# A change to a kernel

A Trainium2 kernel in raw Bass. Each change is traced through the code before it is run; then its result is given, and at the end why.

## The inputs

From the reference program:

~~~python
kernel_name = 'mk_pixart_seq_d1_seqx_r4_915f68'
~~~

The reference program's inputs, by name, type and shape:

~~~text
x: float32 [4, 512, 256]
cond_1024: float32 [4, 256]
ctx_768: float32 [4, 512, 192]
L0_xcond_ln1_w: float32 [256]
L0_xcond_ln1_b: float32 [256]
L0_xcond_g1_w: float32 [256, 256]
L0_xcond_g1_b: float32 [256]
L0_xcond_b1_w: float32 [256, 256]
L0_xcond_b1_b: float32 [256]
L0_xcond_ln2_w: float32 [256]
L0_xcond_ln2_b: float32 [256]
L0_xcond_g2_w: float32 [256, 256]
L0_xcond_g2_b: float32 [256]
L0_xcond_b2_w: float32 [256, 256]
L0_xcond_b2_b: float32 [256]
L0_xcond_sa_wq: float32 [256, 1024]
L0_xcond_sa_wkv: float32 [256, 2048]
L0_xcond_sa_wo: float32 [1024, 256]
L0_xcond_sa_bo: float32 [256]
L0_xcond_ca_lnc_w: float32 [192]
L0_xcond_ca_lnc_b: float32 [192]
L0_xcond_ca_wq: float32 [256, 1024]
L0_xcond_ca_wkv: float32 [192, 2048]
L0_xcond_ca_wo: float32 [1024, 256]
L0_xcond_ca_bo: float32 [256]
L0_xcond_ff_w1: float32 [256, 1024]
L0_xcond_ff_b1: float32 [1024]
L0_xcond_ff_w2: float32 [1024, 256]
L0_xcond_ff_b2: float32 [256]
~~~

## The kernel

This version passes the check below.

~~~python
import concourse.bass as bass
from concourse import mybir
from contextlib import ExitStack
F32 = mybir.dt.float32
F32R = mybir.dt.float32r
ALU = mybir.AluOpType
ACT = mybir.ActivationFunctionType
AX = mybir.AxisListType
NB = 4
N = 512
TT = N // 128
D = 256
KT = D // 128
DC = 192
CK = DC // KT
DH = 64
H = 16
NP = H // 2
FF = 4 * D
FT = FF // 128
EPS = 1e-5
QKV = 3 * 128
WQKV = KT * QKV
WPACK = WQKV + D
PAIRS = 2 * NP * NB
QUADS = PAIRS // 2
FIRST = -4
JOBS = 2 * QUADS
SCALE = DH ** -0.5
LOADS = (5, 7)
def build(nc, x_d, ctx_d, pack_d, cond_d, ada_d, cols_d, ctxln_d, rows_d, w1_d, w2_d, rope_d, out_d):
    stack = ExitStack()
    with stack:
        attention_only = ExitStack()
        def sb(name, shape, dt=F32, where=stack):
            return where.enter_context(nc.sbuf_tensor(name, shape, dt))
        def sem(name):
            return stack.enter_context(nc.semaphore(name))
        x = sb("x", [128, NB, TT, D])
        xn_hi = sb("xn_hi", [128, NB, KT, N], F32R)
        xn_lo = sb("xn_lo", [128, NB, KT, N], F32R)
        ident = sb("ident", [128, 128])
        zero = sb("zero", [128, 1])
        cols = sb("cols", [128, 8 * KT + FT])
        cond = sb("cond", [128, KT, NB])
        ada_scale = sb("ada_scale", [128, 2, KT, NB])
        ada_shift = sb("ada_shift", [128, 2, KT, NB])
        ada_g1 = sb("ada_g1", [128, 2, KT, NB])
        ada_gb = sb("ada_gb", [128, 2, KT, NB])
        bias_rows = sb("bias_rows", [128, 3, D])
        stats = sb("stats", [128, TT, 6])
        mean_var = sb("mean_var", [128, TT, 2])
        rstd = sb("rstd", [128, TT])
        var_eps = sb("var_eps", [128, TT])
        newton = sb("newton", [128, TT])
        centre = sb("centre", [128, TT])
        z = sb("z", [128, TT, D])
        def asb(name, shape, dt=F32):
            return sb(name, shape, dt, attention_only)
        ctx_hi = asb("ctx_hi", [128, NB, KT, N], F32R)
        ctx_lo = asb("ctx_lo", [128, NB, KT, N], F32R)
        w_raw = asb("w_raw", [128, 4, 2 * D])
        tmp = asb("tmp", [128, 2, 2, N])
        lo = asb("lo", [128, 4, 2, N], F32R)
        hi = asb("hi", [128, 2, 2, N], F32R)
        w_hi = asb("w_hi", [128, 4, 2 * D], F32R)
        w_lo = asb("w_lo", [128, 4, 2 * D], F32R)
        rope = asb("rope", [128, 2, N])
        eo = asb("eo", [128, 2, N])
        v = asb("v", [128, 2, TT, D])
        probs = asb("probs", [128, TT, 2, N])
        acc = asb("acc", [128, 2, 2, N])
        neg_max = asb("neg_max", [128, 2, 2, TT])
        max_rows = asb("max_rows", [128, N], F32R)
        pick = asb("pick", [128, 128], F32R)
        ones = asb("ones", [128, DH])
        av = asb("av", [128, N])
        inv = asb("inv", [128, N])
        o_hi = asb("o_hi", [128, 2, N], F32R)
        o_lo = asb("o_lo", [128, 2, N], F32R)
        ctx_in = asb("ctx_in", [128, TT, DC])
        ctx_ln = asb("ctx_ln", [CK, 2, KT])
        attention_only.close()
        w1_hi = sb("w1_hi", [128, KT, FF], F32R)
        w1_lo = sb("w1_lo", [128, KT, FF], F32R)
        w2_hi = sb("w2_hi", [128, FT, D], F32R)
        w2_lo = sb("w2_lo", [128, FT, D], F32R)
        w1_raw = sb("w1_raw", [128, KT, FF])
        w2_raw = sb("w2_raw", [128, FT, D])
        hid = sb("hid", [128, 4, N])
        hid_hi = sb("hid_hi", [128, 4, N], F32R)
        hid_lo = sb("hid_lo", [128, 4, N], F32R)
        ada_w = probs[:, 0:2, :, :].rearrange("p m k d -> p (m k d)")\
            .rearrange("p (m k d) -> p m k d", m=4, k=KT)
        rope_rows = acc[:, 0, 0, 0:2 * TT * 32].rearrange("p (s t f) -> p s t f", s=2, t=TT)
        y = z.rearrange("p t d -> p (t d)").rearrange("p (r n) -> p r n", r=2)
        raw_qk = lo.bitcast(F32)
        ps = stack.enter_context(nc.psum_tensor("ps", [128, 8, N], F32))
        def sum_ps(g):
            return ps[:, 6 if g == PAIRS - 1 else 0, :]
        av_ps = ps[:, 1, :]
        job_ps = (ps[:, 3, :], ps[:, 4, :])
        side_ps = (ps[:, 5, :], ps[:, 6, :])
        last_ps = (ps[:, 7, :], ps[:, 6, :])
        def ln_ps(n, r):
            return ps[:, (6 if n >= LAST - 1 else 1, 7)[r], :]
        def score_ps(i):
            return ps[:, 2 * (i % 2):2 * (i % 2) + 2, :]
        def peak_ps(i):
            return ps[:, 4 + 2 * (i % 2):6 + 2 * (i % 2), :]
        ada_in = sem("ada_in")
        ada2_in = sem("ada2_in")
        cols_in = sem("cols_in")
        rope_in = sem("rope_in")
        rows_in = sem("rows_in")
        x_in = [sem(f"x_in{b}") for b in range(NB)]
        ctx_loaded = sem("ctx_loaded")
        const_ready = sem("const_ready")
        ada_mm = sem("ada_mm")
        ada_step = sem("ada_step")
        rope_wide = sem("rope_wide")
        rope_turned = sem("rope_turned")
        rope_kept = sem("rope_kept")
        ln_step = sem("ln_step")
        ln_guess = sem("ln_guess")
        ln_newton = sem("ln_newton")
        ln_rows = sem("ln_rows")
        ln_turned = sem("ln_turned")
        ln_scaled = sem("ln_scaled")
        ln_split = sem("ln_split")
        biased = sem("biased")
        w_loaded = sem("w_loaded")
        w_high = sem("w_high")
        w_split = sem("w_split")
        projected = sem("projected")
        roped = sem("roped")
        rotated = sem("rotated")
        landed = sem("landed")
        qk_high = sem("qk_high")
        qk_low = sem("qk_low")
        peaked = sem("peaked")
        maxed = sem("maxed")
        max_landed = sem("max_landed")
        v_projected = sem("v_projected")
        v_kept = sem("v_kept")
        scored = sem("scored")
        exped = sem("exped")
        added = sem("added")
        averaged = sem("averaged")
        av_kept = sem("av_kept")
        summed = sem("summed")
        logged = sem("logged")
        guessed = sem("guessed")
        corrected = sem("corrected")
        inverted = sem("inverted")
        o_ready = sem("o_ready")
        o_high = sem("o_high")
        o_low = sem("o_low")
        o_projected = sem("o_projected")
        o_added = sem("o_added")
        ffw_loaded = sem("ffw_loaded")
        ffw2_loaded = sem("ffw2_loaded")
        ffw_high = sem("ffw_high")
        ffw_split = sem("ffw_split")
        hid_mm = sem("hid_mm")
        hid_ready = sem("hid_ready")
        hid_rounded = sem("hid_rounded")
        hid_split = sem("hid_split")
        y_step = sem("y_step")
        y_added = sem("y_added")
        stored = sem("stored")
        X, C = 0, 1
        order = [(X, b, 0) for b in range(NB)]
        order += [(C, b, 0) for b in range(NB)]
        order += [(X, b, 0) for b in range(NB)]
        order += [(X, b, 1) for b in range(NB)]
        LAST = len(order) - 1
        def norm_of(kind, sublayer, b):
            return NB + b if kind == C else (b, 2 * NB + b, 3 * NB + b)[sublayer]
        norm_at = {n: (2 * n - 5, 2 * n - 5, 2 * n - 5, True) for n in range(1, NB)}
        for b in range(NB):
            norm_at[norm_of(C, 0, b)] = (5 + 4 * b, 6 + 4 * b, 7 + 4 * b, False)
            p = QUADS - 5 + 2 * b
            norm_at[norm_of(X, 1, b)] = (p, p, p, True)
        norm_at[norm_of(X, 2, 0)] = (PAIRS - 5, PAIRS - 4, PAIRS - 3, False)
        norm_at[norm_of(X, 2, 1)] = (PAIRS - 3, PAIRS - 2, PAIRS - 1, False)
        norm_at[norm_of(X, 2, 2)] = (PAIRS - 1, None, None, False)
        stats_in = {at[0]: n for n, at in norm_at.items()}
        rows_in_period = {at[1]: n for n, at in norm_at.items()}
        turned_in = {at[2]: n for n, at in norm_at.items()}
        low_in = {at[2] + 1: n for n, at in norm_at.items() if at[2]}
        STATS = 2 * TT + 1
        STEPS = 6
        ADA_STEPS = 4 * KT
        split_in = {8 * w + dp: (w + 1, m) for w in range(NP - 1) for m, dp in enumerate((3, 4, 6, 9))}
        def source(n):
            kind, b, _ = order[n]
            return (x[:, b, :, :], 128) if kind == X else (ctx_in[:, :, :], CK)
        def quad(u):
            w, b = divmod(u, NB)
            return w, b, w // (NP // 2)
        def is_pair(g):
            return 0 <= g < PAIRS
        def is_quad(u):
            return 0 <= u < QUADS
        def is_job(j):
            return 0 <= j < JOBS
        def loads_until(w):
            return 16 * sum(LOADS[i // (NP // 2)] for i in range(w + 1))
        def refine_rstd(eng, n):
            eng.wait_ge(ln_guess, 2 * n + 2)
            eng.tensor_tensor(newton[:, :], rstd[:, :], rstd[:, :], ALU.mult).then_inc(ln_newton, 1)
            eng.wait_ge(ln_newton, STEPS * n + 1)
            eng.tensor_tensor(newton[:, :], newton[:, :], var_eps[:, :], ALU.mult).then_inc(ln_newton, 1)
            eng.wait_ge(ln_newton, STEPS * n + 2)
            eng.tensor_scalar(newton[:, :], newton[:, :], -0.5, 1.5, ALU.mult, ALU.add).then_inc(ln_newton, 1)
            eng.wait_ge(ln_newton, STEPS * n + 3)
            eng.tensor_tensor(rstd[:, :], newton[:, :], rstd[:, :], ALU.mult).then_inc(ln_newton, 1)
            eng.wait_ge(ln_newton, STEPS * n + 4)
            eng.tensor_tensor(newton[:, :], mean_var[:, :, 0], rstd[:, :], ALU.mult).then_inc(ln_newton, 1)
            eng.wait_ge(ln_newton, STEPS * n + 5)
            eng.tensor_scalar(centre[:, :], newton[:, :], -1.0, None, ALU.mult).then_inc(ln_newton, 1)
        def norm_split(eng, n, r):
            kind, b, _ = order[n]
            rows = source(n)[1]
            high, low = (xn_hi, xn_lo) if kind == X else (ctx_hi, ctx_lo)
            eng.wait_ge(ln_scaled, 2 * n + r + 1)
            eng.tensor_tensor(low[0:rows, b, r, :], y[0:rows, r, :], high[0:rows, b, r, :], ALU.subtract)\
               .then_inc(ln_split, 1)
        block = stack.enter_context(nc.Block())
        @block.sync
        def _(sp):
            def load_weights(w):
                raw = w_raw.rearrange("p m (k a c) -> p m k a c", k=KT, a=2)
                for a in range(2):
                    pack = pack_d[2 * w + a]
                    if w < NP // 2:
                        for kt in range(KT):
                            sp.dma_start(raw[:, 0:3, kt, a, :],
                                         pack[:, kt * QKV:(kt + 1) * QKV].rearrange("p (m c) -> p m c", m=3))\
                              .then_inc(w_loaded, 16)
                    else:
                        sp.dma_start(raw[:, 0, :, a, :], pack[:, 0:KT * 128].rearrange("p (k c) -> p k c", k=KT))\
                          .then_inc(w_loaded, 16)
                        for kt in range(KT):
                            at = KT * 128 + kt * 256
                            sp.dma_start(raw[0:CK, 1:3, kt, a, :],
                                         pack[0:CK, at:at + 256].rearrange("p (m c) -> p m c", m=2))\
                              .then_inc(w_loaded, 16)
                sp.dma_start(w_raw[:, 3, :].rearrange("p (a c) -> p a c", a=2),
                             pack_d[2 * w:2 * w + 2, :, WQKV:WPACK].rearrange("a p c -> p a c"))\
                  .then_inc(w_loaded, 16)
            def load_ctx(b):
                sp.dma_start(ctx_in[:, :, :], ctx_d[b].rearrange("(t p) d -> p t d", p=128)).then_inc(ctx_loaded, 16)
            def land(j):
                u, k = divmod(j, 2)
                sp.wait_ge(rotated, 2 * j + 1)
                for a in range(2):
                    g = 2 * u + a
                    if g >= 4:
                        sp.wait_ge(scored, 4 * (g - 4) + 4)
                    for e in range(2):
                        if a == 0 and e == 1:
                            sp.wait_ge(rotated, 2 * j + 2)
                        for h in range(2):
                            rows = DH * h + 32 * e
                            at = 32 * (2 * a + h)
                            sp.dma_start(raw_qk[rows:rows + 32, g % 4, k, :], eo[at:at + 32, e, :])\
                              .then_inc(landed, 16)
            def land_max(g):
                sp.wait_ge(maxed, 4 * g + 4)
                if g == 0:
                    sp.wait_ge(const_ready, 6)
                else:
                    sp.wait_ge(scored, 4 * (g - 1) + 4)
                for h in range(2):
                    sp.dma_start(max_rows[DH * h:DH * h + 1, :].bitcast(F32), neg_max[:, g % 2, h, :])\
                      .then_inc(max_landed, 16)
            sp.dma_start(x[:, 0, :, :], x_d[0].rearrange("(t p) d -> p t d", p=128)).then_inc(x_in[0], 16)
            load_weights(0)
            for b in range(1, NB):
                sp.dma_start(x[:, b, :, :], x_d[b].rearrange("(t p) d -> p t d", p=128)).then_inc(x_in[b], 16)
            load_ctx(0)
            for p in range(FIRST, PAIRS):
                if is_pair(p + 1):
                    land_max(p + 1)
                if is_job(p + 4):
                    land(p + 4)
                if p % 8 == 1 and p // 8 < NP - 1:
                    w = p // 8
                    sp.wait_ge(w_split, 4 * w + 4)
                    load_weights(w + 1)
                n = rows_in_period.get(p)
                if n is not None and order[n][0] == C and order[n][1] + 1 < NB:
                    sp.wait_ge(ln_rows, TT * (n + 1))
                    load_ctx(order[n][1] + 1)
                if p == PAIRS - 6:
                    sp.wait_ge(w_split, 4 * NP)
                    sp.dma_start(w1_raw[:, :, :], w1_d).then_inc(ffw_loaded, 16)
            sp.wait_ge(rotated, 2 * JOBS)
            sp.dma_start(w2_raw[:, :, :], w2_d).then_inc(ffw2_loaded, 16)
            for b in range(NB):
                sp.wait_ge(y_added, b + 1)
                sp.dma_start(out_d[b].rearrange("(t p) d -> p t d", p=128), x[:, b, :, :]).then_inc(stored, 16)
            sp.wait_ge(stored, 16 * NB)
        @block.gpsimd
        def _(pool):
            pool.memset(ident[:, :], 0.0).then_inc(const_ready, 1)
            pool.memset(zero[:, :], 0.0).then_inc(const_ready, 1)
            pool.memset(pick[:, :].bitcast(F32), 1.0).then_inc(const_ready, 1)
            pool.memset(max_rows[:, :].bitcast(F32), 0.0).then_inc(const_ready, 1)
            pool.memset(ones[:, :], 1.0).then_inc(const_ready, 1)
            pool.wait_ge(const_ready, 5)
            pool.affine_select(out=ident[:, :], in_=ident[:, :], compare_op=ALU.not_equal, fill=1.0,
                               base=0, pattern=[[-1, 128]], channel_multiplier=1).then_inc(const_ready, 1)
            def add_probs(g, i):
                if i == 1:
                    pool.wait_ge(exped, 4 * g + 2)
                    if g > 1:
                        pool.wait_ge(summed, g - 1)
                    elif g == 0:
                        pool.wait_ge(rope_wide, 2)
                    pool.tensor_tensor(acc[:, g % 2, :, :], probs[:, 0, :, :], probs[:, 1, :, :], ALU.add)\
                        .then_inc(added, 1)
                else:
                    pool.wait_ge(exped, 4 * g + i + 1)
                    pool.wait_ge(added, 3 * g + i - 1)
                    pool.tensor_tensor(acc[:, g % 2, :, :], acc[:, g % 2, :, :], probs[:, i, :, :], ALU.add).then_inc(added, 1)
            def rotate(j):
                pool.wait_ge(roped, 2 * j + 2)
                if j > 0:
                    pool.wait_ge(landed, 128 * j)
                else:
                    pool.wait_ge(rope_turned, 1)
                pool.tensor_tensor(eo[:, 0, :], tmp[:, 0, 0, :], tmp[:, 1, 1, :], ALU.subtract).then_inc(rotated, 1)
                pool.tensor_tensor(eo[:, 1, :], tmp[:, 0, 1, :], tmp[:, 1, 0, :], ALU.add).then_inc(rotated, 1)
            def add_bias(n):
                b = order[n][1]
                sublayer = sum(1 for kind, _, _ in order[:n] if kind == X) // NB
                pool.wait_ge(ln_rows, TT * (n + 1))
                pool.tensor_tensor(x[:, b, :, :], x[:, b, :, :],
                                   bias_rows[:, sublayer, :].unsqueeze(1).broadcast_to([128, TT, D]),
                                   ALU.add).then_inc(biased, 1)
            def period(p):
                if p in low_in:
                    norm_split(pool, low_in[p], 0)
                    norm_split(pool, low_in[p], 1)
                if is_pair(p):
                    add_probs(p, 1)
                    add_probs(p, 2)
                n = stats_in.get(p)
                if n is not None and norm_at[n][3]:
                    refine_rstd(pool, n)
                if is_pair(p):
                    add_probs(p, 3)
                if n is not None and not norm_at[n][3]:
                    refine_rstd(pool, n)
                if is_job(p + 4):
                    rotate(p + 4)
                n = rows_in_period.get(p)
                if n is not None and order[n][0] == X:
                    add_bias(n)
            pool.wait_ge(rows_in, 16)
            add_bias(0)
            for p in range(FIRST, PAIRS):
                period(p)
            norm_split(pool, LAST - 2, 0)
            norm_split(pool, LAST - 2, 1)
            for n in (LAST - 1, LAST):
                norm_split(pool, n, 0)
                norm_split(pool, n, 1)
                add_bias(n)
        @block.scalar
        def _(act):
            act.preload_act_table_set("natural_log_exp_and_others")
            act.dma_start(cond[:, :, :], cond_d).then_inc(ada_in, 16)
            act.dma_start(ada_w[:, 0:2, :, :], ada_d[:, 0:2]).then_inc(ada_in, 16)
            act.dma_start(cols[:, :], cols_d).then_inc(cols_in, 16)
            act.dma_start(rope_rows[:, 0, :, :], rope_d[:, 0, :, 2, 0:32]).then_inc(rope_in, 16)
            act.dma_start(rope_rows[:, 1, :, :], rope_d[:, 1, :, 2, 32:64]).then_inc(rope_in, 16)
            act.dma_start(ada_w[:, 2:4, :, :], ada_d[:, 2:4]).then_inc(ada2_in, 16)
            act.dma_start(ctx_ln[:, :, :], ctxln_d).then_inc(cols_in, 16)
            act.dma_start(bias_rows[:, :, :], rows_d.partition_broadcast(128)).then_inc(rows_in, 16)
            def guess_rstd(n):
                act.wait_ge(ln_step, STATS * (n + 1))
                act.activation(rstd[:, :], var_eps[:, :], ACT.Ln).then_inc(ln_guess, 1)
                act.wait_ge(ln_guess, 2 * n + 1)
                act.activation(rstd[:, :], rstd[:, :], ACT.Exp, scale=-0.5).then_inc(ln_guess, 1)
            def norm_rows(n):
                src, rows = source(n)
                act.wait_ge(ln_newton, STEPS * (n + 1))
                if n > 0:
                    act.wait_ge(ln_split, 2 * n)
                for tt in range(TT):
                    act.activation(z[:, tt, 0:KT * rows], src[:, tt, :], ACT.Identity, bias=centre[:, tt:tt + 1],
                                   scale=rstd[:, tt:tt + 1]).then_inc(ln_rows, 1)
            def norm(n, r):
                kind, b, ada = order[n]
                rows = source(n)[1]
                act.wait_ge(ln_turned, 2 * n + 2)
                if kind == X:
                    scale, shift = ada_scale[:, ada, r, b:b + 1], ada_shift[:, ada, r, b:b + 1]
                else:
                    scale, shift = ctx_ln[:, 0, r:r + 1], ctx_ln[:, 1, r:r + 1]
                high = (xn_hi if kind == X else ctx_hi)[0:rows, b, r, :]
                turned_rows = ln_ps(n, r)[0:rows, :]
                act.activation(y[0:rows, r, :], turned_rows, ACT.Identity, bias=shift, scale=scale)
                act.activation(high, turned_rows, ACT.Identity, bias=shift, scale=scale).then_inc(ln_scaled, 1)
            def split_weights(w, m):
                act.wait_ge(w_loaded, loads_until(w))
                if w > 0:
                    last = NB * w - 1
                    if m == 0:
                        act.wait_ge(projected, 4 * last + 2)
                    elif m == 1:
                        act.wait_ge(projected, 4 * last + 4)
                    elif m == 2:
                        act.wait_ge(v_projected, 2 * last + 2)
                    else:
                        act.wait_ge(o_projected, 2 * last + 2)
                if m < 2:
                    for kt in range(KT):
                        c = slice(kt * D, (kt + 1) * D)
                        copied = act.copy(w_hi[:, m, c].rearrange("p (e a f) -> p e a f", e=2, a=4),
                                          w_raw[:, m, c].rearrange("p (a e f) -> p e a f", e=2, a=4))
                    copied.then_inc(w_high, 1)
                else:
                    act.copy(w_hi[:, m, :], w_raw[:, m, :]).then_inc(w_high, 1)
            def exp(g, i):
                act.wait_ge(scored, 4 * g + i + 1)
                if g > 0:
                    act.wait_ge(averaged, 4 * (g - 1) + i + 1)
                    act.wait_ge(added, 3 * (g - 1) + max(i, 1))
                act.activation(probs[:, i, :, :], score_ps(i), ACT.Exp, scale=SCALE).then_inc(exped, 1)
            def guess_inverse(g):
                act.wait_ge(summed, g + 1)
                if g > 0:
                    act.wait_ge(inverted, g)
                act.activation(inv[:, :], sum_ps(g), ACT.Ln).then_inc(logged, 1)
                act.wait_ge(logged, g + 1)
                act.activation(inv[:, :], inv[:, :], ACT.Exp, scale=-1.0).then_inc(guessed, 1)
            def high_qk(g):
                act.wait_ge(landed, 128 * (2 * (g // 2) + 2))
                if g >= 2:
                    act.wait_ge(scored, 4 * (g - 2) + 4)
                act.copy(hi[:, g % 2, :, :], raw_qk[:, g % 4, :, :]).then_inc(qk_high, 1)
            def keep_av(g):
                act.wait_ge(averaged, 4 * g + 4)
                if g > 0:
                    act.wait_ge(o_ready, g)
                act.copy(av[:, :], av_ps).then_inc(av_kept, 1)
            def high_o(g):
                act.wait_ge(o_ready, g + 1)
                if g >= 2:
                    act.wait_ge(o_projected, 2 * (g // 2))
                act.copy(o_hi[:, g % 2, :], sum_ps(g)).then_inc(o_high, 1)
            def keep_v(u, r):
                act.wait_ge(v_projected, 2 * u + r + 1)
                if u >= 2:
                    act.wait_ge(averaged, 4 * (2 * u - 3) + 4)
                act.copy(v[:, u % 2, 2 * r:2 * r + 2, :],
                         side_ps[r].rearrange("p (t d) -> p t d", t=2)).then_inc(v_kept, 1)
            def split_ffw(m, c):
                cut = slice(c * N, (c + 1) * N)
                if m == 0:
                    act.wait_ge(v_projected, 2 * QUADS)
                    act.wait_ge(ffw_loaded, 16)
                    high, raw = w1_hi.rearrange("p k f -> p (k f)"), w1_raw.rearrange("p k f -> p (k f)")
                else:
                    act.wait_ge(ffw2_loaded, 16)
                    high, raw = w2_hi.rearrange("p k f -> p (k f)"), w2_raw.rearrange("p k f -> p (k f)")
                act.copy(high[:, cut], raw[:, cut]).then_inc(ffw_high, 1)
            def period(p):
                u = p // 2
                if is_pair(p):
                    for i in range(TT):
                        exp(p, i)
                if is_pair(p - 1):
                    guess_inverse(p - 1)
                if is_pair(p + 2):
                    high_qk(p + 2)
                n = stats_in.get(p)
                at_once = n is not None and norm_at[n][3]
                if at_once:
                    guess_rstd(n)
                    norm_rows(n)
                if is_pair(p - 1):
                    high_o(p - 1)
                if is_pair(p):
                    keep_av(p)
                if n is not None and not at_once:
                    guess_rstd(n)
                keeps_v = p % 2 == 1 and is_quad(u + 1)
                for r in range(2):
                    if p in turned_in:
                        norm(turned_in[p], r)
                    if keeps_v:
                        keep_v(u + 1, r)
                n = rows_in_period.get(p)
                if n is not None and not norm_at[n][3]:
                    norm_rows(n)
                if p in split_in:
                    split_weights(*split_in[p])
                if p in (PAIRS - 2, PAIRS - 1):
                    for c in range(4):
                        split_ffw(p - PAIRS + 2, c)
            split_weights(0, 0)
            act.wait_ge(rope_in, 32)
            for s in range(2):
                act.copy(eo[:, s, :].rearrange("p (t h f) -> p t h f", t=TT, h=4),
                         rope_rows[:, s, :, :].unsqueeze(2).broadcast_to([128, TT, 4, 32])).then_inc(rope_wide, 1)
            act.wait_ge(rope_turned, 1)
            act.copy(rope[:, :, :], ps[:, 1:3, :]).then_inc(rope_kept, 1)
            split_weights(0, 1)
            guess_rstd(0)
            norm_rows(0)
            act.wait_ge(cols_in, 32)
            act.wait_ge(ada_step, ADA_STEPS)
            norm(0, 0)
            norm(0, 1)
            split_weights(0, 2)
            split_weights(0, 3)
            act.wait_ge(ada_step, 2 * ADA_STEPS)
            for p in range(FIRST, PAIRS):
                period(p)
            def gelu(b, f):
                act.wait_ge(hid_mm, 8 * b + f + 1)
                if f >= 4:
                    act.wait_ge(hid_split, 8 * b + f - 3)
                act.activation(hid[:, f % 4, :], ps[:, (f + 2) % 4, :], ACT.Gelu,
                               bias=cols[:, 8 * KT + f:8 * KT + f + 1]).then_inc(hid_ready, 1)
            norm_rows(LAST - 1)
            gelu(0, 0)
            gelu(0, 1)
            gelu(0, 2)
            act.preload_act_table_set("natural_log_exp_and_others")
            guess_inverse(PAIRS - 1)
            gelu(0, 3)
            high_o(PAIRS - 1)
            gelu(0, 4)
            gelu(0, 5)
            norm(LAST - 1, 0)
            norm(LAST - 1, 1)
            gelu(0, 6)
            gelu(0, 7)
            act.preload_act_table_set("natural_log_exp_and_others")
            guess_rstd(LAST)
            gelu(1, 0)
            norm_rows(LAST)
            for f in range(1, 5):
                gelu(1, f)
            norm(LAST, 0)
            norm(LAST, 1)
            for f in range(5, FT):
                gelu(1, f)
            for b in range(2, NB):
                for f in range(FT):
                    gelu(b, f)
        @block.tensor
        def _(pe):
            def modulate(a):
                pe.wait_ge(*((ada_in, 32), (ada2_in, 16))[a])
                for m in (2 * a, 2 * a + 1):
                    for kt in range(KT):
                        for kc in range(KT):
                            mm = pe.matmul(side_ps[a][:, (m * KT + kt) * NB:(m * KT + kt + 1) * NB],
                                           ada_w[:, m, kc, kt * 128:(kt + 1) * 128], cond[:, kc, :],
                                           start=(kc == 0), stop=(kc == KT - 1))
                mm.then_inc(ada_mm, 1)
            def turn_rope():
                pe.wait_ge(const_ready, 6)
                pe.wait_ge(rope_wide, 2)
                for s in range(2):
                    for tt in range(TT):
                        mm = pe.transpose(ps[:, 1 + s, tt * 128:(tt + 1) * 128],
                                          eo[:, s, tt * 128:(tt + 1) * 128], ident[:, :])
                mm.then_inc(rope_turned, 1)
            def parts(out, a_hi, a_lo, b_hi, b_lo, first=True, last=True):
                pe.matmul(out, a_hi, b_hi, start=first, stop=False)
                pe.matmul(out, a_hi, b_lo, start=False, stop=False)
                return pe.matmul(out, a_lo, b_hi, start=False, stop=last)
            def norm(n, r):
                rows = source(n)[1]
                if r == 0:
                    pe.wait_ge(ln_rows, TT * (n + 1))
                    if 0 < n < LAST - 1 and norm_at[n][2] > 0:
                        pe.wait_ge(av_kept, norm_at[n][2] + 1)
                out = ln_ps(n, r)
                for tt in range(TT):
                    mm = pe.transpose(out[0:rows, tt * 128:(tt + 1) * 128],
                                      z[:, tt, r * rows:(r + 1) * rows], ident[:, :])
                mm.then_inc(ln_turned, 1)
            def project(j):
                u, k = divmod(j, 2)
                w, b, phase = quad(u)
                pe.wait_ge(w_split, 4 * w + k + 1)
                pe.wait_ge(ln_split, 2 * norm_of(X, phase, b) + 2)
                if k == 1 and phase == 1:
                    pe.wait_ge(ln_split, 2 * norm_of(C, 0, b) + 2)
                    rows, a_hi, a_lo = CK, ctx_hi, ctx_lo
                else:
                    rows, a_hi, a_lo = 128, xn_hi, xn_lo
                for e in range(2):
                    if 0 < j < 4:
                        pe.wait_ge(roped, 2 * (j - 1) + e + 1)
                    for kt in range(KT):
                        c = slice(kt * 256 + e * 128, kt * 256 + (e + 1) * 128)
                        mm = parts(job_ps[e], w_hi[0:rows, k, c], w_lo[0:rows, k, c],
                                   a_hi[0:rows, b, kt, :], a_lo[0:rows, b, kt, :], kt == 0, kt == KT - 1)
                    mm.then_inc(projected, 1)
            def project_v(u, r):
                w, b, phase = quad(u)
                if r == 0:
                    pe.wait_ge(w_split, 4 * w + 3)
                    if u == 0:
                        pe.wait_ge(ada_step, 2 * ADA_STEPS)
                rows, a_hi, a_lo = (CK, ctx_hi, ctx_lo) if phase == 1 else (128, xn_hi, xn_lo)
                for t in range(2):
                    cut = slice((2 * r + t) * 128, (2 * r + t + 1) * 128)
                    for kt in range(KT):
                        c = slice(kt * 256, (kt + 1) * 256)
                        mm = parts(side_ps[r][:, t * D:(t + 1) * D], a_hi[0:rows, b, kt, cut], a_lo[0:rows, b, kt, cut],
                                   w_hi[0:rows, 2, c], w_lo[0:rows, 2, c], kt == 0, kt == KT - 1)
                mm.then_inc(v_projected, 1)
            def project_out(u, r):
                w = quad(u)[0]
                if r == 0:
                    pe.wait_ge(o_low, 2 * u + 2)
                    pe.wait_ge(w_split, 4 * w + 4)
                out = last_ps[r] if u == QUADS - 1 else side_ps[r]
                for t in range(2):
                    cut = slice((2 * r + t) * 128, (2 * r + t + 1) * 128)
                    for a in range(2):
                        c = slice(a * D, (a + 1) * D)
                        mm = parts(out[:, t * D:(t + 1) * D], o_hi[:, a, cut], o_lo[:, a, cut],
                                   w_hi[:, 3, c], w_lo[:, 3, c], a == 0, a == 1)
                mm.then_inc(o_projected, 1)
            def side_free(p, r):
                u = p // 2
                if p % 2 == 0 and is_quad(u - 1):
                    pe.wait_ge(o_added, 2 * (u - 1) + r + 1)
                if p % 2 == 1 and is_quad(u + 1):
                    pe.wait_ge(v_kept, 2 * (u + 1) + r + 1)
            def score(g, kt):
                if kt == 0:
                    pe.wait_ge(qk_low, g + 1)
                    pe.wait_ge(max_landed, 32 * (g + 1))
                    if g > 0:
                        pe.wait_ge(av_kept, g)
                    if g > 1:
                        pe.wait_ge(o_low, g - 1)
                    if g - 1 in turned_in:
                        pe.wait_ge(ln_scaled, 2 * turned_in[g - 1] + 1)
                if kt >= 2:
                    pe.wait_ge(exped, 4 * g + kt - 1)
                cut = slice(kt * 128, (kt + 1) * 128)
                out = score_ps(kt)
                half = (slice(0, DH), slice(DH, 128))
                q_hi, k_hi = hi[:, g % 2, 0, :], hi[:, g % 2, 1, :]
                q_lo, k_lo = lo[:, g % 4, 0, :], lo[:, g % 4, 1, :]
                for h in range(2):
                    pe.matmul(out[:, h, :], pick[half[h], :], max_rows[half[h], :], start=True, stop=False)
                for h in range(2):
                    pe.matmul(out[:, h, :], k_hi[half[h], cut], q_hi[half[h], :], start=False, stop=False)
                for h in range(2):
                    pe.matmul(out[:, h, :], k_hi[half[h], cut], q_lo[half[h], :], start=False, stop=False)
                for h in range(2):
                    mm = pe.matmul(out[:, h, :], k_lo[half[h], cut], q_hi[half[h], :], start=False, stop=True)
                mm.then_inc(scored, 1)
            def peak(g, i):
                p = g - 1
                if i == 0:
                    pe.wait_ge(qk_high, g + 1)
                    if is_job(p + 3):
                        pe.wait_ge(roped, 2 * (p + 3) + 2)
                if i < 2:
                    side_free(p - 1, i)
                    if i == 1 and p - 1 in turned_in:
                        pe.wait_ge(ln_scaled, 2 * turned_in[p - 1] + 2)
                else:
                    pe.wait_ge(maxed, 4 * g + i - 1)
                cut = slice(i, N, TT)
                out = peak_ps(i)
                for h in range(2):
                    half = slice(DH * h, DH * h + DH)
                    mm = pe.matmul(out[:, h, :], hi[half, g % 2, 0, cut], hi[half, g % 2, 1, :], start=True, stop=True)
                mm.then_inc(peaked, 1)
            def total(g):
                pe.wait_ge(added, 3 * g + 3)
                if is_pair(g + 1):
                    pe.wait_ge(exped, 4 * (g + 1) + 3)
                else:
                    pe.wait_ge(o_added, 2 * (QUADS - 1))
                for h in range(2):
                    mm = pe.matmul(sum_ps(g)[DH * h:DH * h + DH, :], ones[:, :], acc[:, g % 2, h, :], start=True, stop=True)
                mm.then_inc(summed, 1)
            def average(g, kt):
                u, a = divmod(g, 2)
                if kt == 0:
                    pe.wait_ge(v_kept, 2 * u + 2)
                    pe.wait_ge(exped, 4 * g + 3)
                elif kt == 3:
                    pe.wait_ge(exped, 4 * g + 4)
                for h in range(2):
                    c = a * 128 + h * DH
                    mm = pe.matmul(av_ps[DH * h:DH * h + DH, :], v[:, u % 2, kt, c:c + DH], probs[:, kt, h, :],
                                   start=(kt == 0), stop=(kt == TT - 1))
                mm.then_inc(averaged, 1)
            def period(p):
                u = p // 2
                for i in range(TT):
                    if is_pair(p):
                        score(p, i)
                    if is_pair(p + 1):
                        peak(p + 1, i)
                if is_pair(p - 1):
                    total(p - 1)
                if is_pair(p):
                    for kt in range(TT):
                        average(p, kt)
                if is_pair(p + 1):
                    pe.wait_ge(maxed, 4 * (p + 1) + 4)
                if is_job(p + 4):
                    project(p + 4)
                n = turned_in.get(p)
                if n is not None:
                    norm(n, 0)
                    norm(n, 1)
                if p % 2 == 0 and is_quad(u - 1):
                    project_out(u - 1, 0)
                    project_out(u - 1, 1)
                if p % 2 == 1 and is_quad(u + 1):
                    project_v(u + 1, 0)
                    project_v(u + 1, 1)
            turn_rope()
            norm(0, 0)
            norm(0, 1)
            modulate(0)
            modulate(1)
            for p in range(FIRST, PAIRS):
                period(p)
            def mlp(b):
                pe.wait_ge(ln_split, 2 * (norm_of(X, 2, 0) + b) + 2)
                def hidden(f):
                    if f >= 4:
                        pe.wait_ge(hid_ready, 8 * b + f - 3)
                    if b == 0 and f == 2:
                        pe.wait_ge(o_low, PAIRS - 1)
                    if b == 0 and f == 3:
                        pe.wait_ge(av_kept, PAIRS)
                    cut = slice(f * 128, (f + 1) * 128)
                    for kt in range(KT):
                        mm = parts(ps[:, (f + 2) % 4, :], w1_hi[:, kt, cut], w1_lo[:, kt, cut],
                                   xn_hi[:, b, kt, :], xn_lo[:, b, kt, :], kt == 0, kt == KT - 1)
                    mm.then_inc(hid_mm, 1)
                def down(f):
                    if f == 0 and b > 0:
                        pe.wait_ge(y_added, b)
                    pe.wait_ge(hid_split, 8 * b + f + 1)
                    for tt in range(TT):
                        out = ps[:, 4 + tt // 2, tt % 2 * D:(tt % 2 + 1) * D]
                        cut = slice(tt * 128, (tt + 1) * 128)
                        high, low = hid_hi[:, f % 4, cut], hid_lo[:, f % 4, cut]
                        for n, (a, c) in enumerate(((high, w2_hi), (high, w2_lo), (low, w2_hi))):
                            mm = pe.matmul(out, a, c[:, f, :], start=(f == 0 and n == 0 and tt % 2 == 0),
                                           stop=(f == FT - 1 and n == 2), skip_group_check=True)
                    mm.then_inc(y_step, 1)
                def blocks(first, last):
                    for f in range(first, last):
                        if f + 3 < FT:
                            hidden(f + 3)
                        down(f)
                for f in range(3):
                    hidden(f)
                if b == 0:
                    total(PAIRS - 1)
                    pe.wait_ge(ffw_split, 8)
                    blocks(0, 3)
                    project_out(QUADS - 1, 0)
                    project_out(QUADS - 1, 1)
                    blocks(3, 5)
                    pe.wait_ge(o_added, 2 * QUADS)
                    norm(LAST - 1, 0)
                    norm(LAST - 1, 1)
                    blocks(5, FT)
                elif b == 1:
                    blocks(0, 4)
                    pe.wait_ge(ln_scaled, 2 * LAST)
                    norm(LAST, 0)
                    norm(LAST, 1)
                    blocks(4, FT)
                else:
                    blocks(0, FT)
            pe.wait_ge(ffw_split, 4)
            pe.wait_ge(o_added, 2 * (QUADS - 1))
            for b in range(NB):
                mlp(b)
        @block.vector
        def _(dve):
            def gamma(a, kt, beta=0):
                at = ((2 * a + beta) * KT + kt) * NB
                return side_ps[a][:, at:at + NB]
            def col(j, kt):
                return cols[:, j * KT + kt:j * KT + kt + 1]
            def modulate(a):
                dve.wait_ge(ada_mm, a + 1)
                dve.wait_ge(cols_in, 32)
                for kt in range(KT):
                    dve.tensor_scalar(ada_g1[:, a, kt, :], gamma(a, kt), col(4 * a + 2, kt), 1.0, ALU.add, ALU.add)\
                       .then_inc(ada_step, 1)
                at = 4 * KT * a + KT
                dve.wait_ge(ada_step, at)
                for kt in range(KT):
                    dve.scalar_tensor_tensor(ada_gb[:, a, kt, :], ada_g1[:, a, kt, :], col(4 * a + 1, kt),
                                             gamma(a, kt, 1), ALU.mult, ALU.add).then_inc(ada_step, 1)
                for kt in range(KT):
                    dve.tensor_scalar(ada_scale[:, a, kt, :], ada_g1[:, a, kt, :], col(4 * a, kt), None, ALU.mult)\
                       .then_inc(ada_step, 1)
                dve.wait_ge(ada_step, at + 2 * KT)
                for kt in range(KT):
                    dve.tensor_scalar(ada_shift[:, a, kt, :], ada_gb[:, a, kt, :], col(4 * a + 3, kt), None, ALU.add)\
                       .then_inc(ada_step, 1)
            def norm_stats(n):
                kind, b, _ = order[n]
                src = source(n)[0]
                if kind == C:
                    dve.wait_ge(ctx_loaded, 16 * (b + 1))
                elif n < NB:
                    dve.wait_ge(x_in[b], 16)
                else:
                    sublayer = (n - NB) // NB
                    dve.wait_ge(o_added, 2 * (NB * (NP // 2 * sublayer - 1) + b) + 2)
                for tt in range(TT):
                    dve.bn_stats(stats[:, tt, :], src[:, tt, :]).then_inc(ln_step, 1)
                dve.wait_ge(ln_step, STATS * n + TT)
                if n > 0:
                    dve.wait_ge(ln_rows, TT * n)
                for tt in range(TT):
                    dve.bn_aggr(mean_var[:, tt, :], stats[:, tt, :]).then_inc(ln_step, 1)
                dve.wait_ge(ln_step, STATS * n + 2 * TT)
                dve.tensor_scalar(var_eps[:, :], mean_var[:, :, 1], EPS, None, ALU.add).then_inc(ln_step, 1)
            def split_weights(w, m):
                dve.wait_ge(w_high, 4 * w + m + 1)
                if m < 2:
                    for kt in range(KT):
                        c = slice(kt * D, (kt + 1) * D)
                        split = dve.tensor_tensor(w_lo[:, m, c].rearrange("p (e a f) -> p e a f", e=2, a=4),
                                                  w_raw[:, m, c].rearrange("p (a e f) -> p e a f", e=2, a=4),
                                                  w_hi[:, m, c].rearrange("p (e a f) -> p e a f", e=2, a=4),
                                                  ALU.subtract)
                    split.then_inc(w_split, 1)
                else:
                    dve.tensor_tensor(w_lo[:, m, :], w_raw[:, m, :], w_hi[:, m, :], ALU.subtract)\
                       .then_inc(w_split, 1)
            def peak(g, i):
                dve.wait_ge(peaked, 4 * g + i + 1)
                if i == 0 and g > 1:
                    dve.wait_ge(max_landed, 32 * (g - 1))
                dve.tensor_reduce(neg_max[:, g % 2, :, i], peak_ps(i), AX.X, ALU.max, negate=True).then_inc(maxed, 1)
            def normalise(g):
                dve.wait_ge(guessed, g + 1)
                o_ps = sum_ps(g)
                dve.scalar_tensor_tensor(o_ps, o_ps, -1.0, inv[:, :], ALU.mult, ALU.mult).then_inc(corrected, 1)
                dve.wait_ge(corrected, g + 1)
                dve.scalar_tensor_tensor(o_ps, o_ps, 2.0, inv[:, :], ALU.add, ALU.mult).then_inc(inverted, 1)
                dve.wait_ge(inverted, g + 1)
                dve.wait_ge(av_kept, g + 1)
                dve.tensor_tensor(o_ps, o_ps, av[:, :], ALU.mult).then_inc(o_ready, 1)
            def low_o(g):
                dve.wait_ge(o_high, g + 1)
                dve.tensor_tensor(o_lo[:, g % 2, :], sum_ps(g), o_hi[:, g % 2, :], ALU.subtract).then_inc(o_low, 1)
            def low_qk(g):
                dve.wait_ge(qk_high, g + 1)
                dve.tensor_tensor(lo[:, g % 4, :, :], raw_qk[:, g % 4, :, :], hi[:, g % 2, :, :], ALU.subtract)\
                   .then_inc(qk_low, 1)
            def rotate(j, e):
                dve.wait_ge(projected, 2 * j + e + 1)
                if j == 0:
                    dve.wait_ge(rope_kept, 1)
                elif e == 0:
                    dve.wait_ge(rotated, 2 * j)
                dve.tensor_tensor(tmp[:, e, :, :], job_ps[e].unsqueeze(1).broadcast_to([128, 2, N]), rope[:, :, :],
                                  ALU.mult).then_inc(roped, 1)
            def add_out(u, r):
                _, b, phase = quad(u)
                if r == 0:
                    dve.wait_ge(biased, NB * phase + b + 1)
                dve.wait_ge(o_projected, 2 * u + r + 1)
                rows = x[:, b, 2 * r:2 * r + 2, :]
                out = last_ps[r] if u == QUADS - 1 else side_ps[r]
                dve.tensor_tensor(rows, out.rearrange("p (t d) -> p t d", d=D), rows, ALU.add)\
                   .then_inc(o_added, 1)
            def split_ffw(m, c):
                cut = slice(c * N, (c + 1) * N)
                dve.wait_ge(ffw_high, 4 * m + c + 1)
                high, low, raw = ((w1_hi, w1_lo, w1_raw), (w2_hi, w2_lo, w2_raw))[m]
                flat = [t.rearrange("p k f -> p (k f)") for t in (high, low, raw)]
                dve.tensor_tensor(flat[1][:, cut], flat[2][:, cut], flat[0][:, cut], ALU.subtract)\
                   .then_inc(ffw_split, 1)
            def period(p):
                u = p // 2
                if is_pair(p + 1):
                    for i in range(TT):
                        peak(p + 1, i)
                n = stats_in.get(p)
                if n is not None:
                    norm_stats(n)
                if is_pair(p - 1):
                    normalise(p - 1)
                    low_o(p - 1)
                if n is None and is_pair(p + 2):
                    low_qk(p + 2)
                if is_job(p + 4):
                    rotate(p + 4, 0)
                    rotate(p + 4, 1)
                if n is not None and is_pair(p + 2):
                    low_qk(p + 2)
                if p % 2 == 0 and is_quad(u - 1):
                    add_out(u - 1, 0)
                    add_out(u - 1, 1)
                if p in split_in:
                    split_weights(*split_in[p])
                if p in (PAIRS - 2, PAIRS - 1):
                    for c in range(4):
                        split_ffw(p - PAIRS + 2, c)
            norm_stats(0)
            refine_rstd(dve, 0)
            split_weights(0, 0)
            split_weights(0, 1)
            modulate(0)
            norm_split(dve, 0, 0)
            norm_split(dve, 0, 1)
            modulate(1)
            split_weights(0, 2)
            split_weights(0, 3)
            for p in range(FIRST, PAIRS):
                period(p)
            def split_hid(b, f):
                dve.wait_ge(hid_ready, 8 * b + f + 1)
                if f >= 4:
                    dve.wait_ge(y_step, 8 * b + f - 3)
                dve.tensor_copy(hid_hi[:, f % 4, :], hid[:, f % 4, :]).then_inc(hid_rounded, 1)
                dve.wait_ge(hid_rounded, 8 * b + f + 1)
                dve.tensor_tensor(hid_lo[:, f % 4, :], hid[:, f % 4, :], hid_hi[:, f % 4, :], ALU.subtract)\
                   .then_inc(hid_split, 1)
            def add_y(b):
                dve.wait_ge(biased, 2 * NB + b + 1)
                dve.wait_ge(y_step, 8 * b + 8)
                rows = x[:, b, :, :].rearrange("p t d -> p (t d)")
                dve.tensor_tensor(rows, ps[:, 4:6, :].rearrange("p a n -> p (a n)"), rows, ALU.add)\
                   .then_inc(y_added, 1)
            for f in range(3):
                split_hid(0, f)
            normalise(PAIRS - 1)
            split_hid(0, 3)
            low_o(PAIRS - 1)
            split_hid(0, 4)
            add_out(QUADS - 1, 0)
            add_out(QUADS - 1, 1)
            split_hid(0, 5)
            norm_stats(LAST)
            split_hid(0, 6)
            split_hid(0, 7)
            add_y(0)
            refine_rstd(dve, LAST)
            for b in range(1, NB):
                for f in range(FT):
                    split_hid(b, f)
                add_y(b)
def rotation_table():
    import numpy as np
    inv = np.float32(1.0) / np.float32(10000.0) ** (np.arange(0, DH, 2, dtype=np.float32) / np.float32(DH))
    angle = np.arange(N, dtype=np.float32)[:, None] * inv[None, :]
    cos, sin = np.cos(angle), np.sin(angle)
    both = np.stack([np.concatenate([cos, cos], 1), np.concatenate([-sin, sin], 1)])
    both = both.reshape(2, TT, 128, 1, DH).transpose(2, 0, 1, 3, 4)
    factor = np.array([DH ** -0.5] * 2 + [1.0] * 2, np.float32).reshape(1, 1, 1, 4, 1)
    return np.ascontiguousarray(both * factor, np.float32)
def kernel(**inputs):
    import numpy as np
    import concourse.bacc as bacc
    from concourse.bass_utils import run_bass_kernel_spmd
    def get(name):
        return np.asarray(inputs[name if name in inputs else "L0_xcond_" + name])
    def by_rows(a, tiles):
        return a.reshape(tiles, -1, a.shape[-1]).transpose(1, 0, 2)
    def pairs(a, apart):
        a = a.reshape(-1, NP, 2, DH // 2, 2) if apart else a.reshape(-1, NP, 2, 2, DH // 2)
        if apart:
            a = a.transpose(0, 1, 2, 4, 3)
        return a.reshape(-1, NP, 128).transpose(1, 0, 2)
    mid = H * DH
    pack = np.zeros((2 * NP, 128, WPACK), np.float32)
    for first, kind in ((0, "sa"), (NP, "ca")):
        wq, wkv, wo = get(kind + "_wq"), get(kind + "_wkv"), get(kind + "_wo")
        q, k, v = pairs(wq, True), pairs(wkv[:, :mid], True), pairs(wkv[:, mid:], False)
        for p in range(NP):
            if first == 0:
                qkv = by_rows(np.concatenate([q[p], k[p], v[p]], 1), KT)
                pack[p, :, 0:WQKV] = qkv.reshape(128, WQKV)
            else:
                pack[first + p, :, 0:KT * 128] = by_rows(q[p], KT).reshape(128, KT * 128)
                kv = by_rows(np.concatenate([k[p], v[p]], 1), KT)
                pack[first + p, 0:CK, KT * 128:WQKV] = kv.reshape(CK, KT * 256)
            pack[first + p, :, WQKV:WPACK] = wo[p * 128:(p + 1) * 128]
    columns = [get(n).reshape(KT, 128).T for n in
               ("ln1_w", "ln1_b", "g1_b", "b1_b", "ln2_w", "ln2_b", "g2_b", "b2_b")]
    columns.append(get("ff_b1").reshape(FT, 128).T)
    arrays = {
        "x_dram": get("x"),
        "ctx_dram": get("ctx_768"),
        "pack_dram": pack,
        "cond_dram": by_rows(get("cond_1024").T, KT),
        "ada_dram": np.stack([by_rows(get(n), KT) for n in ("g1_w", "b1_w", "g2_w", "b2_w")], 1),
        "cols_dram": np.concatenate(columns, 1),
        "ctxln_dram": np.stack([get(n).reshape(KT, CK).T for n in ("ca_lnc_w", "ca_lnc_b")], 1),
        "rows_dram": np.stack([get(n) for n in ("sa_bo", "ca_bo", "ff_b2")]),
        "w1_dram": by_rows(get("ff_w1"), KT),
        "w2_dram": by_rows(get("ff_w2"), FT),
        "rope_dram": rotation_table(),
    }
    arrays = {n: np.ascontiguousarray(a) for n, a in arrays.items()}
    nc = bacc.Bacc("TRN2", target_bir_lowering=False, num_devices=1)
    args = [nc.dram_tensor(n, a.shape, mybir.dt.from_np(a.dtype), kind="ExternalInput").ap()
            for n, a in arrays.items()]
    out = nc.dram_tensor("out", (NB, N, D), F32, kind="ExternalOutput").ap()
    build(nc, *args, out)
    return run_bass_kernel_spmd(nc, [arrays], core_ids=[0]).results[0]["out"]
~~~

## The check

Each version is built for the chip and then run in the instruction-level simulator with its race detector on. The run must end, and the outputs must be finite and agree with the reference within bounds. A version can fail by a data race, a semaphore race, a deadlock, NaN or inf, wrong values, a read of memory that it has not written, or a refusal by the build. The simulator fills memory that was never written with NaN and refuses most reads of bytes that still belong to an earlier tile.

## Change 1, to the kernel above

~~~diff
--- before.py
+++ after.py
@@ -527,7 +527,7 @@
                 act.wait_ge(hid_mm, 8 * b + f + 1)
                 if f >= 4:
                     act.wait_ge(hid_split, 8 * b + f - 3)
-                act.activation(hid[:, f % 4, :], ps[:, (f + 2) % 4, :], ACT.Gelu,
+                act.activation(hid[:, f % 4, :], ps[:, (f + 3) % 4, :], ACT.Gelu,
                                bias=cols[:, 8 * KT + f:8 * KT + f + 1]).then_inc(hid_ready, 1)
             norm_rows(LAST - 1)
             gelu(0, 0)
@@ -744,13 +744,15 @@
                 def hidden(f):
                     if f >= 4:
                         pe.wait_ge(hid_ready, 8 * b + f - 3)
+                    if b == 0 and f == 1:
+                        pe.wait_ge(o_low, PAIRS - 1)
                     if b == 0 and f == 2:
-                        pe.wait_ge(o_low, PAIRS - 1)
+                        pe.wait_ge(av_kept, PAIRS)
                     if b == 0 and f == 3:
-                        pe.wait_ge(av_kept, PAIRS)
+                        pe.wait_ge(ln_scaled, 2 * (LAST - 1))
                     cut = slice(f * 128, (f + 1) * 128)
                     for kt in range(KT):
-                        mm = parts(ps[:, (f + 2) % 4, :], w1_hi[:, kt, cut], w1_lo[:, kt, cut],
+                        mm = parts(ps[:, (f + 3) % 4, :], w1_hi[:, kt, cut], w1_lo[:, kt, cut],
                                    xn_hi[:, b, kt, :], xn_lo[:, b, kt, :], kt == 0, kt == KT - 1)
                     mm.then_inc(hid_mm, 1)
                 def down(f):
~~~

### Trace

1. The diff, in order.
- `gelu`: the PSUM bank read changes from `(f + 2) % 4` to `(f + 3) % 4`.
- `hidden`, b == 0: the `o_low` wait (63) moves from f=2 to f=1, and the `av_kept` wait (64) from f=3 to f=2. A new wait `ln_scaled >= 2 * (LAST - 1)` stands at f=3.
- `hidden` output: the bank becomes `(f + 3) % 4`.

2. Constants: NP=8, NB=4, PAIRS=64, QUADS=32. `order` has 16 entries, so LAST=15. Old banks for f=0..7 are 2,3,0,1,2,3,0,1. New banks are 3,0,1,2,3,0,1,2. Writer and reader use the same formula, so each `gelu` reads the bank its `hidden` filled. `hid_mm` and `hid_ready` counts do not change.

3. Bank 3, hidden(0). Does anything still read it? The last user is score(63,3), in banks 2 and 3, read by exp(63,3). `average(63, 3)` waits `exped, 4 * g + 4` = 256 earlier on PE. job_ps[0] also lies in bank 3; the last job, 63, ran at p=59, and its `roped` reads are waited for by `peak` at i=0. Closed.

4. Bank 0, hidden(1). sum_ps(62) is bank 0, last read by DVE in low_o(62), which raises `o_low` to 63. The moved wait `o_low, PAIRS - 1` now stands at f=1. exp(63,2) read banks 0 and 1, and `average` waited for it. Closed by the moved wait.

5. Bank 1, hidden(2). After `exp(63, 2)` it has two earlier users. The other is `ln_ps(n, 0)`, bank 1 for n < 14. norm_of(X,2,1)=13 is turned at PAIRS-1=63, so PE transposes norm 13 into banks 1 and 7 at the end of period 63. ACT reads bank 1 in `norm(13, 0)` with two activations, the second raising `ln_scaled` to 27.

6. What orders those ACT reads before hidden(2)? PE waits from norm(13) on are:
- `ffw_split, 4`: DVE work of period 62, following ACT `split_ffw(0, c)` in period 62; earlier than norm 13.
- `o_added, 62`: add_out(30), not dependent on norm 13.
- `ln_split, 26`: norms 0 to 12 only, since 2*12+2=26.
- `o_low, 63`: follows high_o(62), which ACT issues before norm(13).
- `av_kept, 64`: keep_av(63), also issued before norm(13), and already met before the transposes by the PE wait in `norm`.
None reaches past ACT's norm(13,0). PE program order only gives transposes before hidden(2), not ACT's reads before it.

7. Was another edge doing this before the change? Bank 1 was then hidden(3), called inside `blocks(0, 3)`, after `pe.wait_ge(ffw_split, 8)`. That count needs DVE's split of w2, which needs `ffw_high` 8 from ACT `split_ffw(1, 3)`, issued after norm(13,1) in period 63 on a queue that the Trainium skill's TensorE page calls strict FIFO. Now hidden(2) runs in `for f in range(3)`, before that wait. The edge is lost for bank 1.

8. Does the new wait restore it? `ln_scaled >= 28` means norms 0..13 are scaled in full, exactly the needed event. It is tested at f == 3, where the output is bank 2. hidden(2) has been issued by then. It closes nothing for bank 1.

9. Can the overlap occur? ACT waits `ln_turned, 28`, then runs two 512-column activations on bank 1. guess_rstd(14) also stands before norm(13) on ACT and can delay it. PE meanwhile needs only hidden(0) and hidden(1), twelve matmuls. The write and the reads are unordered; on the same bank and quadrants the skill's PSUM page has a PE write against a ScalarE read as a collision.

10. Bank 2, hidden(3): exp(63,3) is its last old reader and was waited for by `average`. Does the new wait deadlock? ACT reaches norm(13) before its gelus and needs only what rests on PE work issued earlier, so it is met. Closed.

11. Later trips: hidden(4) writes bank 3 after `hid_ready` 1, hidden(7) bank 2 after 4. For b=1, hidden(0) follows down(7), whose `hid_split` 8 implies every gelu of b=0. norm(14) and norm(15) use banks 6 and 7; down uses 4 and 5. No clash with 0..3.

12. Weighing: the one fault is PE hidden(2) for b=0 writing bank 1 with nothing ordering it after ACT's reads of norm 13. Wrong values could follow on some schedules, but the missing order exists on all of them. A data race on PSUM bank 1 is forecast to be reported first.

Verdict before the run: it fails with a data race (chance of passing: 4 in 100).

### Result

The version failed with a data race.

~~~text
PsumBankConflict: PSUM bank conflict (core 0): Activation READ(ps) and the earlier PE WRITE(ps) both use PSUM bank 1, partitions 0-31, and nothing orders them: the earlier instruction is PE instruction #5632 and engine Activation is only synchronized with PE instructions through #5614.
Prior Instruction I-11895 :  PE Matmult out=[dt.float32@ps_set+512:[[4096, 128], [1, 512]]] in=[dt.float32r@xn_hi_set+512:[[4096, 128], [1, 512]], dt.float32r@w1_lo_set+1280:[[2048, 128], [1, 128]]] start_tensor_calc=False stop_tensor_calc=True tile_size=(128, 128) tile_position=(0, 0)  update:S[hid_mm]++1
Current Instruction I-4689 : ACT Activation wait:S[ln_turned]>=28 out=[dt.float32@z_set:[[1024, 128], [1, 512]]] in=[dt.float32@ps_set+512:[[4096, 128], [1, 512]], dt.float32@ada_shift_set+9:[[16, 128], [1, 1]], dt.float32@ada_scale_set+9:[[16, 128], [1, 1]], 0] func=ActivationFunctionType.Identity 
~~~

## Trying a fix

Steps 5 to 8 found it: `xn_hi_set+512`, `w1_lo_set+1280` and `hid_mm` are the last matmul of `hidden(2)`; `ada_shift_set+9` with `ln_turned` 28 is `norm(13, 0)`. Both use `ps_set+512`. The `ln_scaled` wait must stand at f == 2.

~~~diff
--- before.py
+++ after.py
@@ -749,5 +749,5 @@
                     if b == 0 and f == 2:
                         pe.wait_ge(av_kept, PAIRS)
-                    if b == 0 and f == 3:
+                    if b == 0 and f == 2:
                         pe.wait_ge(ln_scaled, 2 * (LAST - 1))
                     cut = slice(f * 128, (f + 1) * 128)
~~~

Count 28 of `ln_scaled` comes from `norm(13, 1)`, after every ScalarE read of bank 1, so `hidden(2)` must follow them. The new risk is a deadlock, but the Activation queue reaches that increment without any `hid_mm`: it needs `ln_turned` 28 and the statistics of norm 14, which rest on PE work issued earlier. `hidden(3)` in bank 2 stays covered by `exped` 256. No second fault is found, which weighs for a pass. Chance of passing: 95 in 100.

The patched version passed the check.

The run confirms that the patch cures the order fault in the simulator; the patched version was not run on a chip. The shift of banks stays whole. PE's `hidden(2)` for b == 0 gives up its overlap with ACT's `norm(13, 0)` and `norm(13, 1)`. Count 27 of `ln_scaled` would already cover the bank 1 reads, so 28 asks for one activation pair more than that bank needs, the pair on bank 7.

## Why change 1 failed

The rule that decides the case comes from the message and the Trainium skill's PSUM page: accesses of two engines to one bank and quadrant must be ordered. Before the change, `pe.wait_ge(ffw_split, 8)` protected bank 1, since its chain follows norm 13 on ACT. On a chip (not run), an overlap raises `PSUM_COLLISION` with bad reads, and an early write replaces norm 13's rows.

The trace in hindsight. The forecast of the trace was right. Steps 6 and 7 decided it and hold: step 6 finds no PE wait before `hidden(2)` that reaches past ACT's reads, and step 7 finds the wait that had ordered the bank 1 write before the change. Step 8 holds too: the new wait stood one trip late. The list of step 6 leaves out the `ln_rows` wait for 56 in PE's `norm(13, 0)`; ACT raises that count in period 62, before `norm(13, 0)` on its queue, so the conclusion of the step is unchanged. The first result settles which pair conflicts, and the patched version's pass bears out the closings of steps 3, 4, 10 and 11 as far as the simulator goes.

To carry over. When a rotation of PSUM banks is shifted, list for each bank the last earlier access, read or write, on each engine and every wait ahead of the new first writer, including waits outside the function that the old writer came after. A wait for the right event does not order a write that stands before it on the same queue.
